# Graph attention with edge types, layer norms and a quantized feed-forward layer

A Trainium2 kernel in raw Bass, and a series of changes to it. Each change is traced through the code, then its result is given.

The kernel projects normalised rows into V, Q and K, runs a second projection for each of eight head pairs, and computes masked softmax attention, an output projection, a layer norm and an int8 feed-forward part. Weight chunks 0 to 55 pass through two `stage` slots: ACT copies a high part into `ring[0]`, Pool writes the remainder into `ring[1]` (chunks 52 to 55 go to spare space in `QT` and `AT` instead), and PE multiplies in three passes. Each engine runs its own queue, and semaphores are the only order between engines: `w_high`, `w_low` and `w_used` carry the chunks, `proj_high` and `proj_low` the projection tiles, `t_full`, `t_high` and `t_low` the transposes, and `o_full`, `o_high` and `o_low` the attention outputs. All eight PSUM banks lie in one tensor `PS` and change use from phase to phase. The projections made by `part` use banks `PROJ` and `PROJ + 1`, and the weighted sums use bank `OUT`, which is the same as `PROJ + 1`.

## The inputs

The reference program's inputs, by name, type and shape:

~~~text
x: float32 [384, 1024]
src: int32 [6528]
dst: int32 [6528]
edge_type_5: int32 [6528]
L0_gnn_edge_type_weights: float32 [4]
L0_gnn_wq: float32 [1024, 1024]
L0_gnn_bq: float32 [1024]
L0_gnn_wk: float32 [1024, 1024]
L0_gnn_bk: float32 [1024]
L0_gnn_wv: float32 [1024, 1024]
L0_gnn_bv: float32 [1024]
L0_gnn_wiq: float32 [1024, 1024]
L0_gnn_biq: float32 [1024]
L0_gnn_wik: float32 [1024, 1024]
L0_gnn_bik: float32 [1024]
L0_gnn_wiv: float32 [1024, 1024]
L0_gnn_biv: float32 [1024]
L0_gnn_wo: float32 [1024, 1024]
L0_gnn_bo: float32 [1024]
L0_ffn_clip_x: float32 [1]
L0_ffn_clip_down: float32 [1]
L0_ffn_w_gate: float32 [352, 1024]
L0_ffn_w_up: float32 [352, 1024]
L0_ffn_w_down: float32 [1024, 352]
~~~

## The kernel

This version passes the check below. Parts that the changes do not touch are left out, as marked.

~~~python
from contextlib import ExitStack
import concourse.bass as bass
from concourse import mybir
F32 = mybir.dt.float32
F32R = mybir.dt.float32r
BF16 = mybir.dt.bfloat16
F16 = mybir.dt.float16
I32 = mybir.dt.int32
ALU = mybir.AluOpType
ACT = mybir.ActivationFunctionType
X_AXIS = mybir.AxisListType.X
AXES = (X_AXIS, mybir.AxisListType.XY)
P = 128
N = 384
NT = N // P
C = 1024
KT = C // P
D = 64
HC = C // 2
E = 6528
EPS = 7
EC = 8 * EPS
ONE_HOT = (7, 6)
I_F = 352
I_TILES = [(0, P), (P, P), (2 * P, I_F - 2 * P)]
IT = len(I_TILES)
RING = 4
STAGE = 2
PIECES = [slice(q * C // 4, (q + 1) * C // 4) for q in range(4)]
CV, CIV, CQ, CK, CPAIR, CO = 0, 8, 16, 24, 32, 48
CHUNKS = 56
AHEAD = 2
MAGIC = 1.5 * 2.0 ** 23
NO_EDGE = -1e30
QMAX = 127.0
LN_EPS = 1e-5
SCALE = 1.0 / D ** 0.5
BIAS_V, BIAS_Q, BIAS_K, BIAS_IQ, BIAS_IK, BIAS_IV = (KT * i for i in range(6))
CODE_LOW = -108
def gnn_ffn(nc, x, weights, biases, bias_o, edge_cols, edge_rows, edge_w, clips,
            w_gate_up, w_down, key_rows, down_scale_row, out):
    with ExitStack() as ctx:
        def sb(name, shape, dt):
            return ctx.enter_context(nc.sbuf_tensor(name, shape, dt))
        def sem(name):
            return ctx.enter_context(nc.semaphore(name))
        X = sb("X", [P, NT, C], F32)
        XT = [sb(f"XT{i}", [P, KT, N], F32R) for i in range(2)]
        AT = [sb(f"AT{i}", [P, KT, N], F32R) for i in range(2)]
        QT = [sb(f"QT{i}", [P, KT, N], F32R) for i in range(2)]
        V2 = sb("V2", [P, NT, C], F32)
        stage = sb("stage", [P, STAGE, C], F32)
        ring = [sb(f"ring{i}", [P, RING, C], F32R) for i in range(2)]
        scratch = sb("scratch", [P, 3 * NT * N], F32)
        PT = [[sb(f"PT{h}{i}", [P, NT, N], F32R) for i in range(2)] for h in range(2)]
        Q2 = [[sb(f"Q2{b}{i}", [P, N], F32R) for i in range(2)] for b in range(2)]
        K2 = [sb(f"K2{i}", [P, N], F32R) for i in range(2)]
        ROWS = [slice(h * D, h * D + D) for h in range(2)]
        VA = [sb(f"VA{h}", [P, NT, P], F32R) for h in range(2)]
# ... lines 60 to 86 left out
        PS = ctx.enter_context(nc.psum_tensor("PS", [P, 8, HC], F32))
        PROJ, TPOSE, OUT = 0, 2, 1
        def score_bank(p, h, m):
            return 2 + h * NT + m if p < 7 else 2 + (2 * m + h) % 4
        def turn_bank(p, h, m):
            return 2 + h * NT + m if p < 7 else 2 + (h * NT + m) % 4
        ACC = 4
        INNER_V = (7, 6, 0)
# ... lines 95 to 102 left out
        SM = [scratch[:, h * NT * N:(h + 1) * NT * N].rearrange("p (t n) -> p t n", t=NT) for h in range(2)]
# ... lines 104 to 116 left out
        WO, GATE, UP, DOWN, RED = ((0, 6), (7, 4), (5, 2)), (0, 1, 2), (3, 6, 7), (0, 1, 2, 3, 6, 7), ((1, 3), (4, 5))
        def wo_chunk(c):
            if c < RING:
                return [ring[i][:, c, :] for i in range(2)]
            area, at_c = (QT, (c - RING) * C) if c < 7 else (AT, 0)
            return [area[i][:, :, :].rearrange("p k n -> p (k n)")[:, at_c:at_c + C] for i in range(2)]
        def xq_ps(b):
            return PS[:, 4 + b, :].bitcast(BF16)[:, 0:2 * N].rearrange("p (k n) -> p k n", k=2)
# ... lines 125 to 142 left out
        proj_high = sem("proj_high")
        proj_low = sem("proj_low")
        acc_free = sem("acc_free")
        keys_made = sem("keys_made")
# ... lines 147 to 196 left out
            def __init__(self, eng, s):
                self.eng, self.sem, self.n = eng, s, 0
            def link(self, ins):
                ins.then_inc(self.sem, 1)
                self.n = self.n + 1
            def join(self):
                self.eng.wait_ge(self.sem, self.n)
            def step(self, ins):
                self.link(ins)
                self.join()
        block = ctx.enter_context(nc.Block())
        @block.sync
        def _(sp):
            def load(c, slot):
                sp.dma_start(stage[:, slot, :], weights[bass.ds(c, 1), :, :].rearrange("c p n -> p (c n)")
                             ).then_inc(stage_in[slot], 16)
            def load_ffn(i, j):
                slot = j % 2
                sp.wait_ge(ffn_q, 4 * i + (j + 1))
                buf = 2 if i == 0 and slot == 1 else slot
                if j < IT:
                    sp.dma_start(gu_in[buf], w_gate_up[bass.ds(IT * i + j, 1), :, :].rearrange(
                        "s p (b n) -> p (s b) n", b=2)
                                 ).then_inc(ffn_in[slot], 16)
                sp.dma_start(dn_in[buf], w_down[bass.ds(4 * i + j, 1), :, :].rearrange("s p n -> p (s n)")
                             ).then_inc(ffn_in[slot], 16)
# ... lines 223 to 226 left out
            def chunks(first, last):
                with sp.Fori(first // 2, last // 2) as i:
                    for j in range(2):
                        sp.wait_ge(w_low, 2 * i + (j - 1))
                        load(2 * i + j, j)
# ... lines 232 to 235 left out
            def keys_and_chunks(first, last):
                with sp.Fori(first, last) as i:
                    for j in range(2):
                        sp.wait_ge(key_used, 2 * i + (j + 1))
                        sp.dma_start(key_bc[:, j, :, :], key_rows[bass.ds((2 * i + j) * EPS, EPS), :].unsqueeze(0)
                                     .to_broadcast([P, EPS, P])).then_inc(key_in[j], 16)
                        sp.wait_ge(w_low, 2 * i + (j + 3))
                        load(2 * i + (j + 4), j)
# ... lines 244 to 270 left out
        def _(pool):
# ... lines 272 to 286 left out
            pool.iota(code_e[:, :], pattern=[[4, EC]], base=CODE_LOW + 127,
                      channel_multiplier=0).then_inc(consts, 1)
            def low(c, slot):
                pool.wait_ge(w_high, c + 1)
                for piece in PIECES:
                    ins = pool.tensor_tensor(ring[1][:, slot, piece], stage[:, slot % STAGE, piece],
                                             ring[0][:, slot, piece].bitcast(F32), ALU.subtract)
                ins.then_inc(w_low, 1)
            for c in range(CIV):
                low(c, c % RING)
                if c == 2:
                    pool.wait_ge(bc_in, 16)
                    pool.wait_ge(y_ready, NT)
                if c >= 2:
                    m, hf = (c - 2) // 2, c % 2
                    cs = slice(hf * HC, (hf + 1) * HC)
                    pool.tensor_tensor(X[:, m, cs], X[:, m, cs], bo_bc[:, cs], ALU.add).then_inc(bo_added, 1)
            with pool.Fori(0, 6) as i:
                for j in range(4):
                    low(4 * i + (CIV + j), j)
            for c in range(CPAIR, CPAIR + 4):
                low(c, c % RING)
            def spare_low(c):
                pool.wait_ge(w_high, c + 1)
                high, low_part = wo_chunk(c - CO)
                pool.tensor_tensor(low_part, stage[:, c % STAGE, :], high.bitcast(F32), ALU.subtract).then_inc(w_low, 1)
            def pair_v(u):
                for h, r in enumerate(ROWS):
                    if u:
                        pool.wait_ge(o_full, 2 * u + h - 1)
                    pool.tensor_copy(VA[h][:, :, r], V2[:, :, u * P + h * D:u * P + h * D + D]).then_inc(vp_high, 1)
                    pool.wait_ge(vp_high, 2 * u + h + 1)
                    pool.sem_inc(vp_seen, 1)
                    pool.tensor_tensor(VA[h][:, :, ROWS[1 - h]], V2[:, :, u * P + h * D:u * P + h * D + D],
                                       VA[h][:, :, r].bitcast(F32), ALU.subtract).then_inc(vp_low, 1)
            pair_v(0)
            for c in range(CPAIR + 4, 48):
                low(c, c % RING)
                if c % 2 == 0 and c >= 40:
                    pair_v((c - 38) // 2)
            low(48, 0)
            pair_v(5)
            low(49, 1)
            low(50, 2)
            pair_v(6)
            low(51, 3)
            spare_low(52)
            pair_v(7)
            for c in range(53, CHUNKS):
                spare_low(c)
            for t in range(0, 2 * NT, 2):
                pool.wait_ge(d_scaled, t + 1)
                pool.tensor_tensor(X[:, t // 2, 0:HC], X[:, t // 2, 0:HC], V2[:, t // 2, 0:HC], ALU.add
                                   ).then_inc(y_out[0], 1)
        @block.scalar
        def _(act):
            chain = Chain(act, act_chain)
            act.dma_start(X[:, 1, :], x[P:2 * P, :]).then_inc(x_in[1], 16)
            act.dma_start(edge_row[:, :, :], edge_rows).then_inc(edges_in, 16)
            act.dma_start(edges[:, :, :], edge_cols).then_inc(edges_in, 16)
            act.dma_start(bias[:, :], biases).then_inc(small_in, 16)
            act.dma_start(ew[:, 0, :], edge_w.rearrange("(a n) -> a n", a=1).to_broadcast([P, 4])
                          ).then_inc(small_in, 16)
            act.dma_start(clip[:, 0, :], clips.rearrange("(a n) -> a n", a=1).to_broadcast([P, 2])
                          ).then_inc(small_in, 16)
            act.dma_start(bo_bc, bias_o.rearrange("(a n) -> a n", a=1).to_broadcast([P, C])).then_inc(bc_in, 16)
            act.wait_ge(consts, 10)
            chain.step(act.activation(rs[:, 4, :], kinds[:, 0:NT], ACT.Sqrt))
            def high(c2, c, slot):
                act.wait_ge(stage_in[slot % STAGE], 16 * (c2 + 1))
                act.wait_ge(w_used, c + 1)
                act.activation(ring[0][:, slot, :], stage[:, slot % STAGE, :], ACT.Copy).then_inc(w_high, 1)
            def spare_high(c):
                act.wait_ge(stage_in[c % STAGE], 16 * (c // 2 + 1))
                act.wait_ge(w_used, RING + (CO if c == CHUNKS - 1 else CO - 1))
                act.activation(wo_chunk(c - CO)[0], stage[:, c % STAGE, :], ACT.Copy).then_inc(w_high, 1)
            def t_take(tau, bank, dst):
                act.wait_ge(t_full, tau + 1)
                act.activation(dst, PS[:, bank, 0:N], ACT.Copy).then_inc(t_high, 1)
# ... lines 366 to 372 left out
            def early(dst, chunk0, bias0):
                with act.Fori(0, 2) as i:
                    for j in range(4):
                        high(2 * i + ((chunk0 + AHEAD + j) // 2), 4 * i + (chunk0 + AHEAD + j), (j + AHEAD) % RING)
                        act.wait_ge(w_used, 4 * i + (RING + chunk0 + j + 1))
                        act.activation(dst[0][:, bass.ds(4 * i + j, 1), :].rearrange("p k n -> p (k n)"),
                                       PS[:, PROJ + j % 2, 0:N], ACT.Identity,
                                       bias=bias[:, bass.ds(4 * i + (bias0 + j), 1)]).then_inc(proj_high, 1)
# ... lines 381 to 383 left out
            with act.Fori(0, 2) as i:
                for j in range(4):
                    high(2 * i + ((CIV + AHEAD + j) // 2), 4 * i + (CIV + AHEAD + j), (j + AHEAD) % RING)
                    if j == 3:
                        act.wait_ge(w_used, 4 * i + (RING + CIV + 4))
                        act.wait_ge(ffn_q, 4 * i + (4 + 2))
                        for m in range(NT):
# ... lines 391 to 405 left out
            def q_high(t):
                act.wait_ge(w_used, 2 * t + (RING + CPAIR + 1))
                act.activation(Q2[t % 2][0][:, :], PS[:, PROJ, 0:N], ACT.Identity,
                               bias=bias[:, BIAS_IQ + t:BIAS_IQ + t + 1]).then_inc(proj_high, 1)
            def k_high(t):
                act.wait_ge(w_used, 2 * t + (RING + CPAIR + 2))
                act.activation(K2[0][:, :], PS[:, PROJ + (t < 2), 0:N], ACT.Identity,
                               bias=bias[:, BIAS_IK + t:BIAS_IK + t + 1]).then_inc(proj_high, 1)
            def exps(p, h):
                act.wait_ge(greatest_in, 2 * p + h + 1)
                for m in range(NT):
                    ins = act.activation(SM[h][:, m, :], SM[h][:, m, :], ACT.Exp, scale=-1.0,
                                         bias=smx[:, 0, h * NT + m:h * NT + m + 1],
                                         accum_out=smx[:, 2, h * NT + m:h * NT + m + 1])
                ins.then_inc(exp_done, 1)
            def o_take(u, h):
                r = slice(h * D, h * D + D)
                act.wait_ge(o_full, 2 * u + h + 1)
                act.activation(XT[0][r, u, :], PS[r, OUT, 0:N], ACT.Identity,
                               bias=bias[r, BIAS_IV + u:BIAS_IV + u + 1]).then_inc(o_high, 1)
            def probs_high(u, h):
                for m in range(NT):
                    t_take(6 * u + (KT + h * NT + m), turn_bank(u, h, m), PT[h][0][:, m, :])
            def pair_high(c):
                high(c // 2, c, c % RING)
            pair_high(34)
            q_high(0)
            pair_high(35)
            k_high(0)
            pair_high(36)
            q_high(1)
            for u in range(-1, 5):
                if u >= 0:
                    o_take(u, 0)
                exps(u + 1, 0)
                exps(u + 1, 1)
                k_high(u + 2)
                if u >= 0:
                    o_take(u, 1)
                probs_high(u + 1, 0)
                probs_high(u + 1, 1)
                pair_high(39 + 2 * u)
                pair_high(40 + 2 * u)
                q_high(u + 3)
            o_take(5, 0)
            pair_high(49)
            exps(6, 0)
            exps(6, 1)
            k_high(7)
            o_take(5, 1)
            probs_high(6, 0)
            probs_high(6, 1)
            pair_high(50)
            pair_high(51)
            o_take(6, 0)
            exps(7, 0)
            exps(7, 1)
            spare_high(52)
            o_take(6, 1)
            spare_high(53)
            probs_high(7, 0)
            probs_high(7, 1)
            spare_high(54)
            o_take(7, 0)
            spare_high(55)
            o_take(7, 1)
            chain.step(act.activation(rs[:, 4, :], kinds[:, 0:NT], ACT.Sqrt))
            for m in range(NT):
                act.wait_ge(var_ready, NT + m + 1)
                act.activation(rs[:, 1, m:m + 1], rs[:, 0, m:m + 1], ACT.Sqrt).then_inc(root_ready, 1)
                act.activation(V2[:, m, :], X[:, m, :], ACT.Identity, bias=nmean[:, m:m + 1]).then_inc(centred, 1)
            chain.step(act.activation(rs[:, 4, :], kinds[:, 0:NT], ACT.Sigmoid))
            act.wait_ge(centred, NT)
            act.wait_ge(x_scaled, 1)
            for hf in range(2):
                for m in range(NT):
                    half = V2[:, m, hf * HC:(hf + 1) * HC]
                    act.activation(half, half, ACT.Copy, scale=rs[:, 5, m:m + 1]).then_inc(t_ready, 1)
# ... lines 484 to 498 left out
        def _(pe):
            pe.sem_inc(w_used, RING)
            pe.sem_inc(oh_used, EPS)
            pe.wait_ge(consts, 10)
# ... lines 503 to 508 left out
            def passes(outs, lhs, rhs, start, stop):
                for n, (a, b) in enumerate(((0, 0), (0, 1), (1, 0))):
                    ins = pe.matmul(outs, lhs[a], rhs[b], start=start and n == 0, stop=stop and n == 2,
                                    skip_group_check=True)
                return ins
            def begin(c, a):
                pe.wait_ge(w_low, c + 1)
                if a is not None:
                    pe.wait_ge(proj_low, a + 1)
            def part(slot, bank, src, ks, after=None, turned=False):
                w = [ring[i][:, slot, :].rearrange("p (k o) -> p k o", k=KT) for i in range(2)]
                for k in ks:
                    if turned:
                        pe.wait_ge(t_low, k + 3)
                    ins = passes(PS[:, PROJ + bank, 0:N], [w[i][:, k, :] for i in range(2)],
                                 [src[i][:, k, :] for i in range(2)], k == 0, k == KT - 1)
                    if after and k < KT - 1:
                        after(k)
                return ins
            def finish(ins):
                ins.then_inc(w_used, 1)
            def project(c, a, slot, src):
                begin(c, a)
                finish(part(slot, slot % 2, src, range(KT)))
            with pe.Fori(0, 2) as i:
                for j in range(4):
                    begin(4 * i + j, 4 * i + j)
                    pe.wait_ge(t_low, j + 3)
                    finish(part(j, j % 2, XT, range(KT), turned=j == 0))
            def ffn_turn(i, j):
                pe.wait_ge(ffn_q, 4 * i + (j + 3))
                pe.wait_ge(ffn_evac, 4 * i + (j + 1))
                if j < IT:
                    iw = I_TILES[j][1]
                    for k in range(KT):
                        pe.transpose(gu_ps[:, k, 0:iw], gu_q[0:iw, k // 4, k % 4 * P:(k % 4 + 1) * P], wide[0:iw, 2 * P:2 * P + iw])
                for t, (i0, iw) in enumerate(I_TILES):
                    ins = pe.transpose(dn_ps[0:iw, t, :], dn_q[:, i0:i0 + iw], wide[:, 2 * P:3 * P])
                ins.then_inc(ffn_full, 1)
            with pe.Fori(0, 2) as i:
                for j in range(4):
                    pe.wait_ge(w_low, 4 * i + (CIV + j + 1))
                    pe.wait_ge(proj_low, 2 * j + 4)
                    w = [ring[s][:, j, :].rearrange("p (k o) -> p k o", k=2) for s in range(2)]
                    for k2 in range(2):
                        k = 2 * j + k2
                        for m in range(NT):
                            if k == 0:
                                pe.wait_ge(acc_free, NT * i + (m + 1))
                                if m == 2:
                                    pe.wait_ge(proj_low, 7 + 2)
                            ins = passes(PS[:, INNER_V[m], :], [AT[s][:, k, m * P:(m + 1) * P] for s in range(2)],
                                         [w[s][:, k2, :] for s in range(2)], k == 0, k == KT - 1)
# ... lines 562 to 569 left out
            def edge(e, slot):
                pe.wait_ge(oh_ready, e + 1)
                for s in range(NT):
                    ins = pe.matmul(PS[:, ACC + s, 0:N], onehot[:, slot, 0, s * P:(s + 1) * P],
                                    onehot[:, slot, 1, :], start=False, stop=False, skip_group_check=True)
                ins.then_inc(oh_used, 1)
            with pe.Fori(0, 2) as i:
                for j in range(4):
                    first = 2 * sum(ONE_HOT) * i + (sum(ONE_HOT) * (j // 2) + ONE_HOT[0] * (j % 2))
                    begin(4 * i + (CQ + j), 4 * i + (8 + j))
                    if j == 0:
                        pe.wait_ge(acc_free, 3 * NT)
                    finish(part(j, j % 2, XT, range(KT), lambda k: edge(first + k, k) if k < ONE_HOT[j % 2] else None))
            for s in range(NT):
                ins = pe.matmul(PS[:, ACC + s, 0:N], wide[:, 0:P], wide[:, 0:N], start=False, stop=True,
# ... lines 585 to 590 left out
            pe.transpose(PS[0:KT, TPOSE, 0:P], dsc[:, 1, :], ident[:, :]).then_inc(ds_turned, 1)
            def score(p, tiles):
                for m in tiles:
                    for n, (a, b) in enumerate(((0, 0), (0, 1), (1, 0))):
                        for h, r in enumerate(ROWS):
                            ins = pe.matmul(PS[:, score_bank(p, h, m), 0:N], Q2[p % 2][a][r, m * P:(m + 1) * P],
                                            K2[b][r, :], start=n == 0, stop=n == 2)
                            if n == 2:
                                ins.then_inc(s_full[h], 1)
            def turn_probs(u, h):
                pe.wait_ge(p_ready, 2 * u + h + 1)
                for m in range(NT):
                    if u == 7 and (h, m) > (1, 0):
                        pe.wait_ge(t_low, 2 + KT + 6 * u + m)
                    for n in range(NT):
                        ins = pe.transpose(PS[:, turn_bank(u, h, m), n * P:(n + 1) * P],
                                           SM[h][:, n, m * P:(m + 1) * P], ident[:, :])
                    ins.then_inc(t_full, 1)
            def weigh(u, h):
                pe.wait_ge(vp_low, 2 * u + h + 1)
                if u or h:
                    pe.wait_ge(o_low, 2 * u + h)
                pe.wait_ge(t_low, 2 + KT + 6 * u + NT * (h + 1))
                for m in range(NT):
                    for s in range(2):
                        ins = pe.matmul(PS[:, OUT, 0:N], VA[h][:, m, :], PT[h][s][:, m, :],
                                        start=(m, s) == (0, 0), stop=(m, s) == (NT - 1, 1))
                ins.then_inc(o_full, 1)
            def pair_part(c, ks, bank=0):
                return part(c % RING, bank, QT if c % 2 == 0 else AT, ks)
            def pair_project(c, bank=0):
                finish(pair_part(c, range(KT), bank))
            project(32, 24, 0, QT)
            project(33, 25, 1, AT)
            begin(34, 26)
            pair_part(34, range(0, 6))
            pe.wait_ge(proj_low, 2 + 26)
            score(0, range(NT))
            finish(pair_part(34, range(6, 8)))
            begin(35, 27)
            pair_project(35, 1)
            turn_probs(0, 0)
            turn_probs(0, 1)
            begin(36, 28)
            pair_project(36)
            pe.wait_ge(proj_low, 2 + 28)
            weigh(0, 0)
            for u in range(5):
                pe.wait_ge(proj_low, 2 + 2 * u + 28)
                pe.wait_ge(t_low, 2 + KT + 6 * u + 6)
                score(u + 1, range(NT))
                begin(37 + 2 * u, 2 * u + 30)
                pair_project(37 + 2 * u)
                weigh(u, 1)
                turn_probs(u + 1, 0)
                turn_probs(u + 1, 1)
                begin(38 + 2 * u, 2 * u + 31)
                pair_project(38 + 2 * u)
                weigh(u + 1, 0)
            def output(m, hf, js):
                for j in js:
                    w = [chunk[:, :].rearrange("p (k o) -> p k o", k=2) for chunk in wo_chunk(4 * hf + j)]
                    if m == 0 or (m, hf) == (1, 0):
                        pe.wait_ge(w_low, CO + 4 * hf + j + 1)
                        pe.wait_ge(o_low, 4 * (j + 1))
                    for k2 in range(2):
                        k = 2 * j + k2
                        ins = passes(PS[:, WO[m][hf], :], [XT[i][:, k, m * P:(m + 1) * P] for i in range(2)],
                                     [w[i][:, k2, :] for i in range(2)], k == 0, k == KT - 1)
                    if j == 3:
                        ins.then_inc(wo_full, 1)
            pe.wait_ge(proj_low, 2 + 38)
            pe.wait_ge(t_low, 2 + KT + 6 * 6)
            score(6, range(NT))
            begin(47, 40)
            pair_project(47)
            weigh(5, 1)
            turn_probs(6, 0)
            turn_probs(6, 1)
            pe.wait_ge(proj_low, 2 + 40)
            output(0, 0, (0, 1))
            weigh(6, 0)
            pe.wait_ge(t_low, 2 + KT + 6 * 7)
            score(7, (0, 1))
            output(0, 0, (2,))
            pe.wait_ge(s_free, 2)
            score(7, (2,))
            weigh(6, 1)
            output(0, 1, (0, 1))
            turn_probs(7, 0)
            output(1, 0, (0,))
            turn_probs(7, 1)
            output(1, 0, (1,))
            weigh(7, 0)
            output(1, 0, (2,))
            output(0, 1, (2,))
            weigh(7, 1)
            output(1, 1, (0, 1, 2))
            output(0, 0, (3,))
            output(0, 1, (3,))
            output(1, 0, (3,))
            output(1, 1, (3,))
            output(2, 0, range(4))
            output(2, 1, range(4))
            def keep_clock(n):
                for _ in range(n):
                    pe.matmul(PS[:, 0, 0:N], wide[:, 0:P], wide[:, 0:N], start=True, stop=True)
            def reduce_max(n):
                row, all_rows = RED[n]
                for i in range(3):
                    pe.wait_ge(red_t, 3 * n + i + 1)
                    ins = pe.transpose(PS[0:1, row, i * P:(i + 1) * P], gmx[:, 4 * n + i:4 * n + i + 1], ident[:, :])
                    if n == 1 and i < 2:
                        keep_clock(2)
                ins.then_inc(red_b, 1)
                pe.wait_ge(red_m, n + 1)
                pe.matmul(PS[:, all_rows, 0:1], ones[:, :], gmx[0:1, 8:9], start=True, stop=True).then_inc(red_b, 1)
            reduce_max(0)
            keep_clock(14)
            def turn_ints(k):
                pe.wait_ge(xq_ready, k // 2 * NT + NT)
                if k >= 2:
                    pe.wait_ge(xqt_evac, k - 1)
                for k2 in range(2):
                    for m in range(NT):
                        cs = slice((k % 2 * 2 + k2) * P, (k % 2 * 2 + k2 + 1) * P)
                        ins = pe.transpose(xq_ps(k % 2)[:, k2, m * P:(m + 1) * P], xq[k // 2][:, m, cs],
                                           wide[:, 2 * P:3 * P])
                ins.then_inc(xqt_full, 1)
# ... lines 720 to 745 left out
        def _(dve):
            chain = Chain(dve, dve_chain)
            dve.sem_inc(t_low, 2)
            dve.sem_inc(proj_low, 2)
            dve.sem_inc(acc_free, NT)
            dve.sem_inc(key_used, 2)
            dve.sem_inc(ffn_q, 2)
            dve.sem_inc(ffn_evac, 1)
            def moments(m):
                for g in range(2):
                    chain.link(dve.bn_stats(stats[:, m, g, :], X[:, m, g * HC:(g + 1) * HC]))
                chain.join()
                chain.step(dve.bn_aggr(mv[:, m, :], stats[:, m, :, :].rearrange("p a b -> p (a b)")))
                dve.tensor_scalar(rs[:, 0, m:m + 1], mv[:, m, 1:2], LN_EPS, None, ALU.add).then_inc(var_ready, 1)
            def norm(n, m):
                v, root, inv, two = (rs[:, c, m:m + 1] for c in range(4))
                dve.wait_ge(root_ready, NT * n + m + 1)
                chain.step(dve.reciprocal(inv, root))
                chain.step(dve.scalar_tensor_tensor(two, inv, v, root, ALU.mult, ALU.add))
                chain.step(dve.tensor_scalar(two, two, 0.5, None, ALU.mult))
                chain.step(dve.reciprocal(inv, two))
                dve.tensor_scalar(V2[:, m, :], X[:, m, :], mv[:, m, 0:1], inv,
                                  ALU.subtract, ALU.mult).then_inc(y_ready, 1)
# ... lines 769 to 775 left out
            dve.scalar_tensor_tensor(key_row[:, :], edge_row[:, 0, :], float(N), edge_row[:, 1, :],
                                     ALU.mult, ALU.add).then_inc(keys_made, 1)
            def t_rest(tau, bank, high, low):
                dve.wait_ge(t_high, tau + 1)
                dve.tensor_tensor(low, PS[:, bank, 0:N], high.bitcast(F32), ALU.subtract).then_inc(t_low, 1)
            for k in range(KT):
                t_rest(k, k, XT[0][:, k, :], XT[1][:, k, :])
            SRC, DST, KEY, TYP, NEG, VAL = range(6)
# ... lines 784 to 798 left out
            def tile_low(a, k, b, dst, col):
                dve.wait_ge(proj_high, a + 1)
                at_k = [dst[s][:, bass.ds(k, 1), :].rearrange("p k n -> p (k n)") for s in range(2)]
                dve.scalar_tensor_tensor(at_k[1], PS[:, PROJ + b, 0:N], bias[:, bass.ds(col, 1)],
                                         at_k[0].bitcast(F32), ALU.add, ALU.subtract).then_inc(proj_low, 1)
            dve.wait_ge(small_in, 3 * 16)
            def to_ints(both, turned):
# ... lines 806 to 821 left out
            def later_edge(s, b, n):
                dve.wait_ge(key_in[b], n)
                cols = bass.ds(s * EPS, EPS) if not isinstance(s, int) else slice(s * EPS, (s + 1) * EPS)
                dve.wait_ge(key_used, s + 2)
                chain.step(dve.tensor_tensor(same[:, :, :], key_bc[:, b, :, :],
                                             ecol[:, KEY, cols].unsqueeze(2).to_broadcast([P, EPS, P]),
                                             ALU.is_equal))
                chain.step(dve.tensor_tensor(same[:, :, :], same[:, :, :],
                                             tri[:, :].unsqueeze(1).to_broadcast([P, EPS, P]), ALU.mult))
                dve.tensor_reduce(dup[:, cols], same[:, :, :], X_AXIS, ALU.max).then_inc(key_used, 1)
            def ffn_step(i, j):
                dve.wait_ge(ffn_in[j % 2], [64 * i + 32, 48 * i + 32, 64 * i + 64, 48 * i + 48][j])
                buf = 2 if i == 0 and j % 2 == 1 else j % 2
                gu = [(gu_in[buf], gu_q, wsc, bass.ds(IT * i + j, 1))] if j < IT else []
                to_ints(gu + [(dn_in[buf], dn_q, dsc, bass.ds(4 * i + j, 1))], 4 * i + (j + 1))
            base = chain.n
# ... lines 838 to 856 left out
            def one_hot(first, before, n):
                for s in range(n):
                    e = first + s
                    dve.wait_ge(oh_used, before + (min(s, ONE_HOT[1] - 1) + 1 + EPS))
                    dve.tensor_scalar(onehot[:, s, 0, :], iota[:, :], ecol[:, SRC, bass.ds(e, 1)],
                                      ecol[:, VAL, bass.ds(e, 1)], ALU.is_equal, ALU.mult)
                    dve.tensor_scalar(onehot[:, s, 1, :], iota[:, :], ecol[:, DST, bass.ds(e, 1)],
                                      None, ALU.is_equal).then_inc(oh_ready, 1)
            def q_tile(s, b):
                tile_low(s + 8, s, b, QT, s + BIAS_Q)
            ROUND = sum(ONE_HOT)
# ... lines 868 to 878 left out
            chain.step(dve.tensor_scalar(ew[:, 5, :], ew[:, 4, :], 1.0 / SCALE, None, ALU.mult))
            chain.step(dve.tensor_scalar(clip[:, 2, :], clip[:, 1, :], 1.0, None, ALU.add))
            chain.step(dve.reciprocal(clip[:, 3, :], clip[:, 2, :]))
            chain.step(dve.tensor_scalar(clip[:, 2, :], clip[:, 3, :], 1.0 / QMAX, None, ALU.mult))
            code = PS[:, ACC:ACC + NT, 0:N]
            dve.wait_ge(code_full, 1)
            kind = SM[0].bitcast(I32)
            chain.step(dve.tensor_scalar(kind, code.bitcast(I32), 21, 3, ALU.logical_shift_right, ALU.bitwise_and))
            chain.step(dve.tensor_scalar(mask, code, 0.0, NO_EDGE, ALU.is_equal, ALU.mult))
            base = chain.n
            with dve.Fori(0, 4) as w:
                chain.n = 2 * w + base
                tile_low(2 * w + 16, 2 * w, 0, AT, 2 * w + BIAS_K)
                chain.step(dve.tensor_scalar(SM[1], kind, kinds[:, bass.ds(w, 1)], ew[:, 5, bass.ds(w, 1)],
                                             ALU.is_equal, ALU.mult))
                tile_low(2 * w + 17, 2 * w + 1, 1, AT, 2 * w + (BIAS_K + 1))
                chain.step(dve.tensor_tensor(mask, mask, SM[1], ALU.add))
            chain.n = base + 8
            dve.wait_ge(ds_turned, 1)
            dve.tensor_copy(ds_row[:, :], PS[0:KT, TPOSE, 0:P]).then_inc(ds_made, 1)
            def q_low(t):
                dve.wait_ge(proj_high, 2 * t + 25)
                dve.scalar_tensor_tensor(Q2[t % 2][1][:, :], PS[:, PROJ, 0:N], bias[:, BIAS_IQ + t:BIAS_IQ + t + 1],
                                         Q2[t % 2][0][:, :].bitcast(F32), ALU.add, ALU.subtract).then_inc(proj_low, 1)
            def k_low(t):
                dve.wait_ge(proj_high, 2 * t + 26)
                dve.scalar_tensor_tensor(K2[1][:, :], PS[:, PROJ + (t < 2), 0:N], bias[:, BIAS_IK + t:BIAS_IK + t + 1],
                                         K2[0][:, :].bitcast(F32), ALU.add, ALU.subtract).then_inc(proj_low, 1)
            def masked(p, h, tiles):
                for m in tiles:
                    dve.wait_ge(s_full[h], NT * p + m + 1)
                    dve.sem_inc(s_seen, 1)
                    ins = dve.tensor_tensor_reduce(SM[h][:, m, :], PS[:, score_bank(p, h, m), 0:N], mask[:, m, :],
                                                   -SCALE, 3e38, ALU.add, ALU.min,
                                                   smx[:, 0, h * NT + m:h * NT + m + 1])
                    if (p, m) == (7, 0):
                        ins.then_inc(s_free, 1)
                    if m == NT - 1:
                        ins.then_inc(greatest_in, 1)
            def normalise(p, h):
                hs = slice(h * NT, (h + 1) * NT)
                dve.wait_ge(exp_done, 2 * p + h + 1)
                chain.step(dve.reciprocal(smx[:, 3, hs], smx[:, 2, hs]))
                for m in range(NT):
                    ins = dve.tensor_scalar(SM[h][:, m, :], SM[h][:, m, :], smx[:, 3, h * NT + m:h * NT + m + 1],
                                            None, ALU.mult)
                ins.then_inc(p_ready, 1)
            def o_rest(u, h):
                r = ROWS[h]
                dve.wait_ge(o_high, 2 * u + h + 1)
                chain.step(dve.scalar_tensor_tensor(XT[1][r, u, :], PS[r, OUT, 0:N], bias[r, BIAS_IV + u:BIAS_IV + u + 1],
                                                    XT[0][r, u, :].bitcast(F32), ALU.add, ALU.subtract))
                dve.tensor_tensor(XT[1][r, u, :], PS[ROWS[1 - h], OUT, 0:N], XT[1][r, u, :].bitcast(F32), ALU.add
                                  ).then_inc(o_low, 1)
            def probs_low(u, h):
                for m in range(NT):
                    t_rest(6 * u + (KT + h * NT + m), turn_bank(u, h, m), PT[h][0][:, m, :], PT[h][1][:, m, :])
            q_low(0)
            k_low(0)
            q_low(1)
            for u in range(-1, 7):
                if u < 6:
                    masked(u + 1, 0, range(NT))
                    masked(u + 1, 1, range(NT))
                else:
                    for h, tiles in ((0, (0, 1)), (1, (0,)), (0, (2,)), (1, (1, 2))):
                        masked(7, h, tiles)
                if u >= 0:
                    o_rest(u, 0)
                normalise(u + 1, 0)
                normalise(u + 1, 1)
                if u < 6:
                    k_low(u + 2)
                if u >= 0:
                    o_rest(u, 1)
                probs_low(u + 1, 0)
                probs_low(u + 1, 1)
                if u < 5:
                    q_low(u + 3)
            o_rest(7, 0)
            o_rest(7, 1)
            def greatest(n):
                row, all_rows = RED[n]
                dve.wait_ge(red_b, 2 * n + 1)
                dve.tensor_reduce(gmx[0:1, 8:9], PS[0:1, row, 0:3 * P], X_AXIS, ALU.max).then_inc(red_m, 1)
                dve.wait_ge(red_b, 2 * n + 2)
                chain.step(dve.tensor_tensor(gmx[:, 9 + n:10 + n], PS[:, all_rows, 0:1], clip[:, 2, n:n + 1], ALU.mult))
            most, least, over, under = (smx[:, c, :] for c in range(4))
            for m in range(NT):
                mean, inv = mv[:, m, 0:1], rs[:, 2, m:m + 1]
                for hf in range(2):
                    t = 2 * m + hf
                    cs = slice(hf * HC, (hf + 1) * HC)
                    dve.wait_ge(wo_full, t + 1)
                    dve.sem_inc(s_seen, 1)
                    chain.step(dve.tensor_tensor_reduce(X[:, m, cs], PS[:, WO[m][hf], :], X[:, m, cs], 1.0, -3e38,
                                                        ALU.add, ALU.max, most[:, t:t + 1]))
                    chain.link(dve.bn_stats(stats[:, m, hf, :], X[:, m, cs]))
                    if t < 2 * NT - 1:
                        chain.link(dve.tensor_reduce(least[:, t:t + 1], X[:, m, cs], X_AXIS, ALU.min))
                chain.join()
                chain.step(dve.bn_aggr(mv[:, m, :], stats[:, m, :, :].rearrange("p a b -> p (a b)")))
                dve.tensor_scalar(nmean[:, m:m + 1], mean, -1.0, None, ALU.mult)
                dve.tensor_scalar(rs[:, 0, m:m + 1], mv[:, m, 1:2], LN_EPS, None, ALU.add).then_inc(var_ready, 1)
                if m == NT - 1:
                    chain.step(dve.tensor_reduce(least[:, t:t + 1], X[:, m, cs], X_AXIS, ALU.min))
                t = 2 * m
                chain.link(dve.tensor_scalar(over[:, m:m + 1], most[:, t:t + 1], most[:, t + 1:t + 2], mean,
# ... lines 987 to 1001 left out
            def round_off(src, dst):
                chain.step(dve.tensor_scalar(src, src, QMAX, -QMAX - 1.0, ALU.min, ALU.max))
                return dve.tensor_scalar(dst, src, MAGIC, MAGIC, ALU.add, ALU.subtract)
# ... lines 1005 to 1035 left out
NAMES = ["x", "weights", "biases", "bias_o", "edge_cols", "edge_rows", "edge_w", "clips",
         "w_gate_up", "w_down"]
def layout(x, src, dst, edge_type_5, L0_gnn_edge_type_weights, L0_gnn_wq, L0_gnn_bq, L0_gnn_wk, L0_gnn_bk,
           L0_gnn_wv, L0_gnn_bv, L0_gnn_wiq, L0_gnn_biq, L0_gnn_wik, L0_gnn_bik, L0_gnn_wiv, L0_gnn_biv,
           L0_gnn_wo, L0_gnn_bo, L0_ffn_clip_x, L0_ffn_clip_down, L0_ffn_w_gate, L0_ffn_w_up, L0_ffn_w_down):
    import numpy as np
    def tiles(w):
        return np.asarray(w).reshape(KT, P, KT, P).transpose(0, 3, 2, 1).reshape(KT, P, C)
    def halves(w):
        return np.asarray(w).reshape(2, HC, 4, 2, P).transpose(0, 2, 4, 3, 1).reshape(8, P, C)
    pairs = np.stack([tiles(L0_gnn_wiq), tiles(L0_gnn_wik)], axis=1).reshape(16, P, C)
    weights = np.concatenate([tiles(L0_gnn_wv), halves(L0_gnn_wiv), tiles(L0_gnn_wq), tiles(L0_gnn_wk), pairs,
                              halves(L0_gnn_wo)])
    biases = np.concatenate([np.asarray(b).reshape(KT, P) for b in
# ... lines 1050 to 1064 left out
def kernel(**inputs):
# ... lines 1066 to 1070 left out
    args = [nc.dram_tensor(f"in_{n}", arrays[f"in_{n}"].shape, mybir.dt.from_np(arrays[f"in_{n}"].dtype),
                           kind="ExternalInput").ap() for n in NAMES]
    key_rows = nc.dram_tensor("key_rows", (EC, P), F32, kind="Internal").ap()
    down_scale_row = nc.dram_tensor("down_scale_row", (C,), F32, kind="Internal").ap()
    out = nc.dram_tensor("out", (N, C), F32, kind="ExternalOutput").ap()
# ... lines 1076 to 1079 left out
~~~

## The check

Each version is built for the chip and then run in the instruction-level simulator with its race detector on. The run must end, and the outputs must be finite and agree with the reference within bounds. A version can fail by a data race (a PSUM bank conflict among them), a semaphore race, a deadlock, NaN or inf, wrong values, a read of memory that it has not written, or a refusal by the build. The simulator fills memory that was never written with NaN and refuses most reads of bytes that still belong to an earlier tile.

## Change 1, to the kernel above

~~~diff
--- before.py
+++ after.py
@@ -904,8 +904,8 @@
                 dve.wait_ge(proj_high, 2 * t + 26)
                 dve.scalar_tensor_tensor(K2[1][:, :], PS[:, PROJ + (t < 2), 0:N], bias[:, BIAS_IK + t:BIAS_IK + t + 1],
                                          K2[0][:, :].bitcast(F32), ALU.add, ALU.subtract).then_inc(proj_low, 1)
-            def masked(p, h, tiles):
-                for m in tiles:
+            def masked(p, h):
+                for m in range(NT):
                     dve.wait_ge(s_full[h], NT * p + m + 1)
                     dve.sem_inc(s_seen, 1)
                     ins = dve.tensor_tensor_reduce(SM[h][:, m, :], PS[:, score_bank(p, h, m), 0:N], mask[:, m, :],
@@ -937,12 +937,8 @@
             k_low(0)
             q_low(1)
             for u in range(-1, 7):
-                if u < 6:
-                    masked(u + 1, 0, range(NT))
-                    masked(u + 1, 1, range(NT))
-                else:
-                    for h, tiles in ((0, (0, 1)), (1, (0,)), (0, (2,)), (1, (1, 2))):
-                        masked(7, h, tiles)
+                masked(u + 1, 0)
+                masked(u + 1, 1)
                 if u >= 0:
                     o_rest(u, 0)
                 normalise(u + 1, 0)
~~~

The change drops the `tiles` argument of `masked`, so that for pair 7, as for the others, DVE takes all three tiles of head 0 and then all three of head 1. Two things are to be checked: whether `greatest_in` at 15 and 16 still follows all three tiles of each `SM[h]`, and whether `s_free` reaches 2 without DVE first needing a score from `score(7, (2,))`.

`masked` raises `greatest_in` only at `m == NT - 1`. Pair 7 gives count 15 at the end of head 0 and count 16 at the end of head 1, and each follows tiles 0 and 1 of the same `SM[h]` in DVE's queue. The meaning of both counts holds.

`score` raises each `s_full[h]` once per tile, so pairs 0 to 6 leave both at 21 and `score(7, (0, 1))` brings them to 23. PE then runs `output(0, 0, (2,))` and stops at `pe.wait_ge(s_free, 2)`, because tile 2 reuses banks 2 and 3. `s_free` rises only where `(p, m) == (7, 0)`, once per head.

DVE now runs `masked(7, 0)` whole. Tile 0 raises `s_free` to 1, and tile 1 passes at `s_full[0]` 23. Tile 2 waits for 24, which only `score(7, (2,))` gives. The second `s_free` increment belongs to `masked(7, 1)`, queued behind that wait. PE waits for DVE and DVE for PE, and ACT's `exps(7, 0)` stays at `greatest_in` 15.

Verdict: it deadlocks.

Result: the version deadlocked.

~~~text
DeadlockException: Deadlock detected!
simulate(): machine quiescent with 31 timeline(s) still parked — deadlock:
  core 0 I-1331: parked on DeviceAcquire { device: Engine { engine: Activation, component: WAIT_STAGE }, role: OTHER, parts: DeviceParts { mask: 65535, mode: 0 } }
  core 0 I-1331: parked on SemWait { wait: SyncWait { sync_type: semaphore, id: 142, ant_name: Some("greatest_in"), wait_mode: sem_ge_imm, wait_value: Some(15), wait_reg: None }, receive_overhead_ns: 8 }
  core 0 I-1332: parked on DeviceAcquire { device: Engine { engine: Activation, component: WAIT_STAGE }, role: OTHER, parts: DeviceParts { mask: 65535, mode: 0 } }
  core 0 I-1333: parked on DeviceAcquire { device: Engine { engine: Activation, component: WAIT_STAGE }, role: OTHER, parts: DeviceParts { mask: 65535, mode: 0 } }
[cut]
~~~

## Change 2, to the kernel above

~~~diff
--- before.py
+++ after.py
@@ -627,7 +627,7 @@
             pe.wait_ge(proj_low, 2 + 26)
             score(0, range(NT))
             finish(pair_part(34, range(6, 8)))
-            begin(35, 27)
+            begin(35, 26)
             pair_project(35, 1)
             turn_probs(0, 0)
             turn_probs(0, 1)
~~~

The change lowers the `proj_low` count that PE waits for in `begin` ahead of chunk 35 from 28 to 27. Two things are to be checked: whether the waits PE has passed by `pair_project(35, 1)` prove that `k_low(0)` has read bank `PROJ + 1`, and whether `w_low` at 36 still proves both parts of chunk 35 present in ring slot 3.

`proj_low` starts at 2 and rises once per tile. The V, Q and K projections give 24 tiles, so `q_low(0)` raises it to 27 and `k_low(0)` to 28. `k_low(0)` waits for `proj_high` 26, which `k_high(0)` raises, so count 28 means that both readers of chunk 33's output in bank `PROJ + 1` have finished. Between the two parts of chunk 34, PE executes `pe.wait_ge(proj_low, 2 + 26)`, ahead of `score(0, range(NT))`. That is 28 already. The new `begin(35, 26)` asks for 27 after this point, and `pair_project(35, 1)` still writes bank `PROJ + 1` only after `k_low(0)` has read it.

The other wait in `begin` is unchanged: `pe.wait_ge(w_low, c + 1)` asks for 36. Pool makes chunks in order, so `low(35, 3)` raises 36 with its last piece. It first waited for `w_high` 36, raised by `pair_high(35)` after writing `ring[0]` slot 3. Both parts of chunk 35 are present.

Verdict: it passes the check.

Result: the version passed the check.

## Change 3, to the kernel above

~~~diff
--- before.py
+++ after.py
@@ -955,6 +955,16 @@
                 probs_low(u + 1, 1)
                 if u < 5:
                     q_low(u + 3)
+            masked(7, 0, (0, 1))
+            masked(7, 1, (0,))
+            o_rest(6, 0)
+            masked(7, 0, (2,))
+            masked(7, 1, (1, 2))
+            normalise(7, 0)
+            normalise(7, 1)
+            o_rest(6, 1)
+            probs_low(7, 0)
+            probs_low(7, 1)
             o_rest(7, 0)
             o_rest(7, 1)
             def greatest(n):
~~~

The change adds, between DVE's loop over `u` and `o_rest(7, 0)`, calls of `masked`, `normalise` and `probs_low` for pair 7 and of `o_rest` for pair 6; the loop stays. Two things are to be checked: whether the `score_bank(7, h, m)` banks hold pair 7's scores whenever `masked` reads them, and whether `o_low` and `t_low` rise exactly once per finished result.

The loop's last trip, `u` = 6, has already run all of pair 7's `masked`, `normalise` and `probs_low`, and both `o_rest` calls of pair 6. `score_bank(7, 0, 0)` and `turn_bank(7, 1, 1)` are both 2. The added `masked(7, 0, (0, 1))` waits for `s_full[0]` 22 and 23, already at 24, and reads turned probabilities there instead of scores. The values are wrong, but `probs_low(7, 1)` has waited for `t_high` 56, so those PE writes are ordered.

The loop leaves `o_low` at 14 and `t_low` at 58. `weigh(7, 0)` needs `vp_low` 15, `o_low` 14 and `t_low` 55, so PE is free to write bank `OUT`. The added `o_rest(6, 0)` waits only for `o_high` 13, raised long before, and reads that bank. Nothing orders the two. The Trainium skill's page "PSUM — Partial Sum Buffer" makes such a pair on one bank and quadrant a collision.

Its second instruction then raises `o_low` to 15 for an old result, releasing `weigh(7, 1)` early, but only after the colliding read.

Verdict: it fails with a data race.

Result: the version failed with a data race.

~~~text
PsumBankConflict: PSUM bank conflict (core 0): DVE READ(PS) and the earlier PE WRITE(PS) both use PSUM bank 1, partitions 0-31, and nothing orders them: the earlier instruction is PE instruction #1783 and engine DVE is only synchronized with PE instructions through #1771. Two engines may not access one 2048-byte PSUM bank within the same 32-partition quadrant at the same time, reads included and whether or not their bytes overlap (here partitions 0-127 on PE and 0-63 on DVE): the bank is one single-ported RAM per partition and the hardware does not arbitrate. On trn2 the NEFF runs to completion and NRT reports TRAINIUM_NC_ERROR_TYPE_PSUM_COLLISION (NRT_EXEC_COMPLETED_WITH_ERR, code 1004), a colliding read can return corrupted data and a colliding Activation or DVE write is mostly dropped; measured for every pairing of a PE write, an Activation read or write and a DVE read or write in one block, clean across quadrants and across banks. Order the two with a semaphore wait, or put them on different banks. (neuron-cc's scheduler fences such pairs, in a pass concourse does not run; Tile serializes the accesses to each PSUM bank.)
[cut]
~~~

## Change 4, on top of change 2

~~~diff
--- before.py
+++ after.py
@@ -631,7 +631,7 @@
             pair_project(35, 1)
             turn_probs(0, 0)
             turn_probs(0, 1)
-            begin(36, 28)
+            begin(36, 27)
             pair_project(36)
             pe.wait_ge(proj_low, 2 + 28)
             weigh(0, 0)
@@ -639,14 +639,15 @@
                 pe.wait_ge(proj_low, 2 + 2 * u + 28)
                 pe.wait_ge(t_low, 2 + KT + 6 * u + 6)
                 score(u + 1, range(NT))
-                begin(37 + 2 * u, 2 * u + 30)
+                begin(37 + 2 * u, 2 * u + 28)
                 pair_project(37 + 2 * u)
                 weigh(u, 1)
                 turn_probs(u + 1, 0)
                 turn_probs(u + 1, 1)
-                begin(38 + 2 * u, 2 * u + 31)
-                pair_project(38 + 2 * u)
-                weigh(u + 1, 0)
+                if u < 5:
+                    begin(38 + 2 * u, 2 * u + 29)
+                    pair_project(38 + 2 * u)
+                    weigh(u + 1, 0)
             def output(m, hf, js):
                 for j in js:
                     w = [chunk[:, :].rearrange("p (k o) -> p k o", k=2) for chunk in wo_chunk(4 * hf + j)]
@@ -662,12 +663,12 @@
             pe.wait_ge(proj_low, 2 + 38)
             pe.wait_ge(t_low, 2 + KT + 6 * 6)
             score(6, range(NT))
-            begin(47, 40)
+            begin(47, 38)
             pair_project(47)
             weigh(5, 1)
             turn_probs(6, 0)
             turn_probs(6, 1)
-            pe.wait_ge(proj_low, 2 + 40)
+            pe.wait_ge(proj_low, 2 + 40 - 1)
             output(0, 0, (0, 1))
             weigh(6, 0)
             pe.wait_ge(t_low, 2 + KT + 6 * 7)
@@ -904,8 +905,8 @@
                 dve.wait_ge(proj_high, 2 * t + 26)
                 dve.scalar_tensor_tensor(K2[1][:, :], PS[:, PROJ + (t < 2), 0:N], bias[:, BIAS_IK + t:BIAS_IK + t + 1],
                                          K2[0][:, :].bitcast(F32), ALU.add, ALU.subtract).then_inc(proj_low, 1)
-            def masked(p, h, tiles):
-                for m in tiles:
+            def masked(p, h):
+                for m in range(NT):
                     dve.wait_ge(s_full[h], NT * p + m + 1)
                     dve.sem_inc(s_seen, 1)
                     ins = dve.tensor_tensor_reduce(SM[h][:, m, :], PS[:, score_bank(p, h, m), 0:N], mask[:, m, :],
@@ -937,12 +938,8 @@
             k_low(0)
             q_low(1)
             for u in range(-1, 7):
-                if u < 6:
-                    masked(u + 1, 0, range(NT))
-                    masked(u + 1, 1, range(NT))
-                else:
-                    for h, tiles in ((0, (0, 1)), (1, (0,)), (0, (2,)), (1, (1, 2))):
-                        masked(7, h, tiles)
+                masked(u + 1, 0)
+                masked(u + 1, 1)
                 if u >= 0:
                     o_rest(u, 0)
                 normalise(u + 1, 0)
~~~

The change lowers several `proj_low` counts that PE waits for from chunk 36 on, puts the loop's second half under `if u < 5`, and makes `masked` take whole heads for pair 7 too. Two things are to be checked: whether `q_low` and `k_low` have read bank `PROJ` before each next projection writes it, and whether `s_free` reaches 2 without DVE needing `score(7, (2,))`.

`proj_low` starts at 2, so `q_low(1)` raises it to 29, `k_low(1)` to 30 and `q_low(2)` to 31. For chunk 36 the count is 28, but `turn_probs(0, 0)` has waited for `normalise(0, 0)`, which DVE runs after `q_low(1)`. For chunk 37, at `u` = 0, `begin(37 + 2 * u, 2 * u + 28)` asks for 29. PE's earlier waits are `proj_low` 30 and `t_low` 16, and DVE runs `q_low(2)` after the `probs_low(0, 1)` that gives 16.

On ACT, `q_high(2)` follows `pair_high(37)` and `pair_high(38)` and reads chunk 36's output in bank `PROJ` after `w_used` 41. `w_low` 38 depends on `pair_high(37)` but not on `pair_high(38)` or `q_high(2)`. `pair_project(37)` can therefore write bank `PROJ` while `q_high(2)` reads it, and nothing orders the two.

The whole-head `masked(7, 0)` would also stop at `s_full[0]` 24 with `s_free` at 1, while PE waits for 2 before `score(7, (2,))`. PE meets chunk 37 long before pair 7. `if u < 5` is always true in `range(5)`.

Verdict: it fails with a data race.

Result: the version failed with a data race.

~~~text
PsumBankConflict: PSUM bank conflict (core 0): PE WRITE(PS) and the earlier Activation READ(PS) both use PSUM bank 0, partitions 0-31, and nothing orders them: the earlier instruction is Activation instruction #139 and engine PE is only synchronized with Activation instructions through #137. Two engines may not access one 2048-byte PSUM bank within the same 32-partition quadrant at the same time, reads included and whether or not their bytes overlap (here partitions 0-127 on Activation and 0-127 on PE): the bank is one single-ported RAM per partition and the hardware does not arbitrate. On trn2 the NEFF runs to completion and NRT reports TRAINIUM_NC_ERROR_TYPE_PSUM_COLLISION (NRT_EXEC_COMPLETED_WITH_ERR, code 1004), a colliding read can return corrupted data and a colliding Activation or DVE write is mostly dropped; measured for every pairing of a PE write, an Activation read or write and a DVE read or write in one block, clean across quadrants and across banks. Order the two with a semaphore wait, or put them on different banks. (neuron-cc's scheduler fences such pairs, in a pass concourse does not run; Tile serializes the accesses to each PSUM bank.)
[cut]
~~~

## Change 5, to the kernel above

~~~diff
--- before.py
+++ after.py
@@ -631,7 +631,7 @@
             pair_project(35, 1)
             turn_probs(0, 0)
             turn_probs(0, 1)
-            begin(36, 28)
+            begin(36, 27)
             pair_project(36)
             pe.wait_ge(proj_low, 2 + 28)
             weigh(0, 0)
~~~

The change lowers the `proj_low` count that PE waits for in `begin` ahead of chunk 36 from 29 to 28. Two things are to be checked: whether `q_high(1)` and `q_low(1)` have read bank `PROJ` before `pair_project(36)` writes it, and whether the `p_ready` counts awaited in `turn_probs(0, 0)` and `turn_probs(0, 1)` imply that `q_low(1)` has completed on DVE.

`pair_project(36)` writes bank `PROJ`, last filled by chunk 34. `q_high(1)` reads it after `w_used` 39, and `q_low(1)` reads it after `proj_high` 27, which `q_high(1)` raises. `q_low(1)` brings `proj_low` from 28 to 29, so the new count 28 alone proves the tiles only up to `k_low(0)`. The proof for this bank has to come from another wait.

PE passes `turn_probs(0, 0)` and `turn_probs(0, 1)` first, which wait for `p_ready` 1 and 2. Those come from `normalise(0, 0)` and `normalise(0, 1)`. Each waits for `exp_done`, which `exps(0, h)` raises after `greatest_in`, itself raised by the third tile of `masked(0, h)`. On DVE, `q_low(1)` stands ahead of `masked(0, 0)`, and on ACT, `q_high(1)` stands ahead of `exps(0, 0)`. The Trainium skill's page "PSUM — Partial Sum Buffer" calls both queues strict FIFO. `p_ready` 1 therefore follows both reads of bank `PROJ`, and the write of chunk 36 comes after them.

Verdict: it passes the check.

Result: the version passed the check.

## Change 6, to the kernel above

This one passes the check and is taken as given; later changes start from it.

~~~diff
--- before.py
+++ after.py
@@ -320,15 +320,14 @@
                     pool.tensor_tensor(VA[h][:, :, ROWS[1 - h]], V2[:, :, u * P + h * D:u * P + h * D + D],
                                        VA[h][:, :, r].bitcast(F32), ALU.subtract).then_inc(vp_low, 1)
             pair_v(0)
-            for c in range(CPAIR + 4, 48):
+            for c in range(CPAIR + 4, 40):
                 low(c, c % RING)
-                if c % 2 == 0 and c >= 40:
-                    pair_v((c - 38) // 2)
-            low(48, 0)
-            pair_v(5)
-            low(49, 1)
+            for u in range(5):
+                pair_v(u + 1)
+                for c in (40 + 2 * u, 41 + 2 * u):
+                    low(c, c % RING)
+            pair_v(6)
             low(50, 2)
-            pair_v(6)
             low(51, 3)
             spare_low(52)
             pair_v(7)
~~~

## Change 7, on top of change 6

~~~diff
--- before.py
+++ after.py
@@ -451,6 +451,7 @@
             exps(6, 0)
             exps(6, 1)
             k_high(7)
+            pair_high(50)
             o_take(5, 1)
             probs_high(6, 0)
             probs_high(6, 1)
~~~

The change adds a call of `pair_high(50)` on the Scalar engine ahead of `o_take(5, 1)`, and the call after `probs_high(6, 1)` stays. Two things are to be checked: whether `stage` slot 0 holds chunk 50 at every read by `pair_high(50)`, and whether each `w_high` count that Pool awaits in `low` and `spare_low` from chunk 50 on stands for the chunk it names.

`pair_high(50)` reads `stage` slot 0 after `stage_in[0]` 16 * 26 = 416, so its first read finds chunk 50. `spare_high(52)` waits for 432 on the same slot, so another load follows, and the second call has no wait keeping it ahead of that load.

For `w_high`, `pair_high(49)` leaves 50 and the first call raises 51, so `low(50, 2)` starts rightly. The second call raises 52, the count of `low(51, 3)`, while `ring[0]` slot 3 still holds chunk 47; later counts are one chunk short as well.

Both calls write `ring[0]` slot 2, and `low(50, 2)` reads it in four pieces. Between them ACT waits for `o_full` 12 and `t_full` up to 50. `weigh(5, 1)` needs from Pool only `pair_v(5)` and `w_low` 48, both done before `pair_v(6)` and `low(50, 2)`. The second write is unordered against those reads. It is met first: `w_high` 52 rises when that write completes, and both printed load helpers would hold chunk 52 for `w_low` 51, which `low(50, 2)` raises.

Verdict: it fails with a data race.

Result: the version failed with a data race.

~~~text
RaceCondition: Single-core race (core 0)
WRITE(ring0) without proper synchronization with prior op READ(ring0) which is Pool instruction #253, but this WRITE is only synchronized with Pool instructions through #244.
Prior Instruction I-515 :  PL TensorTensor wait:S[w_high]>=51 out=[dt.float32r@ring1_set+2048:[[4096, 128], [1, 256]]] in=[dt.float32@stage_set:[[2048, 128], [1, 256]], dt.float32@ring0_set+2048:[[4096, 128], [1, 256]]] op=AluOpType.subtract 
Current Instruction I-1327 : ACT Activation wait:S[w_used]>=51 out=[dt.float32r@ring0_set+2048:[[4096, 128], [1, 1024]]] in=[dt.float32@stage_set:[[2048, 128], [1, 1024]], 0, 1, 0] func=ActivationFunctionType.Copy  update:S[w_high]++1
~~~
